# A change to a kernel

A Trainium2 kernel in Tile for eight cores. Each change is traced through the code before it is run; then its result is given, and at the end why.

## The reference

~~~python
import numpy as np
import jax
import jax.numpy as jnp
def _softmax(x, axis=-1):
    return jax.nn.softmax(x, axis=axis)
def _gelu(x):
    return jax.nn.gelu(x, approximate=True)
def _silu(x):
    return jax.nn.silu(x)
def _sigmoid(x):
    return jax.nn.sigmoid(x)
def _layernorm(x, axis=-1, eps=1e-05):
    m = jnp.mean(x, axis=axis, keepdims=True)
    v = jnp.var(x, axis=axis, keepdims=True)
    return (x - m) / jnp.sqrt(v + eps)
def _scatter_add(tgt, idx, src, axis=0):
    return tgt.at[idx].add(src)
def _segment_sum(src, seg, n):
    return jax.ops.segment_sum(src, seg, n)
kernel_name = 'mk_adaln_d1_jaxref_r8_571bf2'
def setup_float32(seed: int=0):
    np.random.seed(seed)
    _w = jnp.asarray
    def _L0_attn_setup():
        import jax, jax.numpy as jnp
        import numpy as np
        ROPE_THETA = 10000.0
        def rope(t, rot_dim):
            S = t.shape[-2]
            half = rot_dim // 2
            inv_freq = 1.0 / ROPE_THETA ** (jnp.arange(0, rot_dim, 2, dtype=jnp.float32) / rot_dim)
            freqs = jnp.arange(S, dtype=jnp.float32)[:, None] * inv_freq[None, :]
            freqs = jnp.repeat(freqs, 2, axis=-1)
            cos, sin = (jnp.cos(freqs), jnp.sin(freqs))
            t_rot, t_pass = (t[..., :rot_dim], t[..., rot_dim:])
            x = t_rot.reshape(*t_rot.shape[:-1], half, 2)
            rh = jnp.stack([-x[..., 1], x[..., 0]], axis=-1).reshape(t_rot.shape)
            t_rot = t_rot * cos + rh * sin
            return jnp.concatenate([t_rot, t_pass], axis=-1)
        def feature_map(x):
            norm = jnp.sqrt(jnp.sum(x * x, axis=-1, keepdims=True))
            return x / jnp.maximum(norm, 1e-12)
        key = jax.random.key(0)
        kx, kwi, kwo = jax.random.split(key, 3)
        B, S, D = (8, 512, 256)
        scale = 0.02
        return {'X': jax.random.normal(kx, (B, S, D), dtype=jnp.float32), 'W_in': jax.random.normal(kwi, (3 * D, D), dtype=jnp.float32) * scale, 'b_in': jnp.zeros((3 * D,), dtype=jnp.float32), 'W_out': jax.random.normal(kwo, (D, D), dtype=jnp.float32) * scale, 'b_out': jnp.zeros((D,), dtype=jnp.float32)}
    _L0_attn_in = _L0_attn_setup()
    def _L0_ffn_setup():
        import jax, jax.numpy as jnp
        import numpy as np
        E = 8
        H = 256
        F = 704
        TOPK = 2
        key = jax.random.key(0)
        ks = jax.random.split(key, 5)
        std = 0.02
        x = jax.random.normal(ks[0], (4, 256, H), dtype=jnp.float32)
        router_w = jax.random.normal(ks[1], (E, H), dtype=jnp.float32) * std
        Wg = jax.random.normal(ks[2], (E, F, H), dtype=jnp.float32) * std
        Wu = jax.random.normal(ks[3], (E, F, H), dtype=jnp.float32) * std
        Wd = jax.random.normal(ks[4], (E, H, F), dtype=jnp.float32) * std
        return {'x': x, 'router_w': router_w, 'Wg': Wg, 'Wu': Wu, 'Wd': Wd}
    _L0_ffn_in = _L0_ffn_setup()
    _L0_c = _w((lambda *s: np.random.randn(*s).astype(np.float32) * 0.05)(4, 256))
    _L0_wmod = _w((lambda *s: np.random.randn(*s).astype(np.float32) * 0.05)(256, 6 * 256) * 256 ** (-0.5))
    _d = {'L0_attn_X': _L0_attn_in['X'], 'L0_attn_W_in': _L0_attn_in['W_in'], 'L0_attn_b_in': _L0_attn_in['b_in'], 'L0_attn_W_out': _L0_attn_in['W_out'], 'L0_attn_b_out': _L0_attn_in['b_out'], 'L0_ffn_router_w': _L0_ffn_in['router_w'], 'L0_ffn_Wg': _L0_ffn_in['Wg'], 'L0_ffn_Wu': _L0_ffn_in['Wu'], 'L0_ffn_Wd': _L0_ffn_in['Wd'], 'L0_c': _L0_c, 'L0_wmod': _L0_wmod}
    _x0 = _d['L0_attn_X']
    _d['L0_attn_X'] = jax.random.normal(jax.random.fold_in(jax.random.key(0), 1), (4, 256, 256), dtype=_x0.dtype)
    del _x0
    return _d
def reference_float32(L0_attn_X, L0_attn_W_in, L0_attn_b_in, L0_attn_W_out, L0_attn_b_out, L0_ffn_router_w, L0_ffn_Wg, L0_ffn_Wu, L0_ffn_Wd, L0_c, L0_wmod):
    def _L0_attn_ref(X, W_in, b_in, W_out, b_out):
        import jax, jax.numpy as jnp
        import numpy as np
        ROPE_THETA = 10000.0
        def rope(t, rot_dim):
            S = t.shape[-2]
            half = rot_dim // 2
            inv_freq = 1.0 / ROPE_THETA ** (jnp.arange(0, rot_dim, 2, dtype=jnp.float32) / rot_dim)
            freqs = jnp.arange(S, dtype=jnp.float32)[:, None] * inv_freq[None, :]
            freqs = jnp.repeat(freqs, 2, axis=-1)
            cos, sin = (jnp.cos(freqs), jnp.sin(freqs))
            t_rot, t_pass = (t[..., :rot_dim], t[..., rot_dim:])
            x = t_rot.reshape(*t_rot.shape[:-1], half, 2)
            rh = jnp.stack([-x[..., 1], x[..., 0]], axis=-1).reshape(t_rot.shape)
            t_rot = t_rot * cos + rh * sin
            return jnp.concatenate([t_rot, t_pass], axis=-1)
        def feature_map(x):
            norm = jnp.sqrt(jnp.sum(x * x, axis=-1, keepdims=True))
            return x / jnp.maximum(norm, 1e-12)
        D = X.shape[-1]
        QKV = jnp.einsum('bsd,ed->bse', X, W_in) + b_in
        Q, K, V = jnp.split(QKV, 3, axis=-1)
        rot_dim = D // 2
        Q = rope(Q, rot_dim)
        K = rope(K, rot_dim)
        A = jnp.sum(feature_map(K) * V, axis=-2)
        Y = A[:, None, :] * Q
        Y = jnp.einsum('bsd,ed->bse', Y, W_out) + b_out
        return Y + X
    def _L0_ffn_ref(x, router_w, Wg, Wu, Wd):
        import jax, jax.numpy as jnp
        import numpy as np
        E = 8
        H = 256
        F = 704
        TOPK = 2
        orig_shape = x.shape
        xt = x.reshape(-1, orig_shape[-1])
        logits = xt @ router_w.T
        probs = jax.nn.softmax(logits, axis=-1)
        topk_w, topk_idx = jax.lax.top_k(probs, TOPK)
        topk_w = topk_w / jnp.sum(topk_w, axis=-1, keepdims=True)
        onehot = jax.nn.one_hot(topk_idx, E, dtype=topk_w.dtype)
        comb = jnp.einsum('tk,tke->te', topk_w, onehot)
        out = jnp.zeros_like(xt)
        for e in range(E):
            gate = jax.nn.silu(xt @ Wg[e].T)
            up = xt @ Wu[e].T
            out = out + gate * up @ Wd[e].T * comb[:, e:e + 1]
        return out.reshape(orig_shape)
    x = L0_attn_X
    mod = (_silu(L0_c) @ L0_wmod).reshape(L0_c.shape[0], 6, 1, -1)
    sa, ca, ga, sb, cb, gb = (mod[:, 0], mod[:, 1], mod[:, 2], mod[:, 3], mod[:, 4], mod[:, 5])
    ga = (2 * (ga >= 0) - 1) * jnp.maximum(jnp.abs(ga), 0.25)
    gb = (2 * (gb >= 0) - 1) * jnp.maximum(jnp.abs(gb), 0.25)
    h = _layernorm(x, axis=-1) * (1 + ca) + sa
    x = x + ga * _L0_attn_ref(h, L0_attn_W_in, L0_attn_b_in, L0_attn_W_out, L0_attn_b_out)
    h = _layernorm(x, axis=-1) * (1 + cb) + sb
    x = x + gb * _L0_ffn_ref(h, L0_ffn_router_w, L0_ffn_Wg, L0_ffn_Wu, L0_ffn_Wd)
    return x
_drawn_inputs = setup_float32
def setup_float32(seed=0):
    import zlib
    import numpy as np
    out = dict(_drawn_inputs(seed))
    spreads = {'L0_attn_b_in': (0.0, 0.66), 'L0_attn_b_out': (0.0, 0.348)}
    factors = {'L0_attn_W_in': 3.551,
     'L0_attn_W_out': 3.371,
     'L0_ffn_router_w': 8.0,
     'L0_ffn_Wg': 8.0,
     'L0_ffn_Wu': 8.0,
     'L0_ffn_Wd': 8.0}
    for name, (base, spread) in spreads.items():
        noise = np.random.default_rng([zlib.crc32(name.encode()), seed]).standard_normal(out[name].shape)
        drawn = base * np.exp(spread * noise) if base else spread * noise
        out[name] = jnp.asarray(drawn.astype(out[name].dtype))
    for name, factor in factors.items():
        out[name] = (out[name] * factor).astype(out[name].dtype)
    return out
def setup_inputs():
    return {k: jnp.asarray(v).astype(jnp.bfloat16) for k, v in setup_float32(0).items()}
def reference(**inputs):
    out = reference_float32(**{k: v.astype(jnp.float32) for k, v in inputs.items()})
    return jax.tree.map(lambda v: v.astype(jnp.bfloat16), out)
~~~

## The kernel

This version passes the check below.

~~~python
import numpy as np
import concourse.bass as bass
from concourse import mybir
from concourse.replica_groups import get_cc_xor_peer_info
BF = mybir.dt.bfloat16
FH = mybir.dt.float16
F32 = mybir.dt.float32
ACTF = mybir.ActivationFunctionType
ALU = mybir.AluOpType
AX = ("core_a", "core_b")
def input_shard_spec():
    return {
        "L0_attn_X": (AX, None, None),
        "L0_c": (AX, None),
        "L0_ffn_Wg": ("hbm", None, None),
        "L0_ffn_Wu": ("hbm", None, None),
        "L0_ffn_Wd": ("hbm", None, None),
    }
def _tables():
    inv = 1.0 / 10000.0 ** (np.arange(0, 128, 2, dtype=np.float64) / 128.0)
    fr = np.repeat(np.arange(256, dtype=np.float64)[:, None] * inv[None, :], 2, axis=1)
    sign = np.tile([-1.0, 1.0], 64)[None, :]
    cos, sin = np.cos(fr), np.sin(fr) * sign
    tok = lambda t: t.reshape(2, 128, 128).transpose(1, 0, 2).reshape(128, 256)
    cat = np.concatenate([np.eye(128), tok(cos), tok(sin), cos.T, sin.T], axis=1)
    return cat.astype(np.float16)
def kernel(tc, ins, outs):
    nc = tc.nc
    out = outs[0]
    X, C = ins["L0_attn_X"], ins["L0_c"]
    W_in, b_in = ins["L0_attn_W_in"], ins["L0_attn_b_in"]
    W_out, b_out = ins["L0_attn_W_out"], ins["L0_attn_b_out"]
    RW, Wg, Wu, Wd, WM = (ins["L0_ffn_router_w"], ins["L0_ffn_Wg"], ins["L0_ffn_Wu"],
                          ins["L0_ffn_Wd"], ins["L0_wmod"])
    V, S, G, T = nc.vector, nc.scalar, nc.gpsimd, nc.tensor
    tables = nc.inline_tensor(_tables(), name="const_tables")
    ET = mybir.EngineType
    with (
        tc.sbuf_pool(name="sb", bufs=1) as sb,
        tc.sbuf_pool(name="wk", bufs=3) as wk,
        tc.psum_pool(name="ps", bufs=8) as psp,
        tc.manual_schedule(engines={ET.PE, ET.Activation, ET.DVE, ET.Pool, ET.SP}),
    ):
        def ps(shape, dt=F32, name="ps"):
            return psp.tile(shape, dt, name=name, tag="ps")
        def swap(ap):
            return bass.AP(ap.tensor, ap.offset + 1, [*list(ap.ap)[:-1], [2, ap.shape[-1] // 2], [-1, 2]])
        x = sb.tile([128, 2, 256], BF, name="x")
        nc.sync.dma_start(out=x[:], in_=X[0].rearrange("(a p) d -> p a d", p=128))
        winT = sb.tile([128, 2, 768], BF, name="winT")
        nc.sync.dma_start(out=winT[:], in_=W_in[:, :], transpose=True)
        wmA = sb.tile([128, 2, 768], BF, name="wmA")
        wmB = sb.tile([128, 2, 768], BF, name="wmB")
        WMr = WM.rearrange("(k p) n -> p k n", p=128)
        S.dma_start(out=wmA[:], in_=WMr[:, :, 0:768])
        ccol = sb.tile([128, 2], BF, name="ccol")
        bocol = sb.tile([128, 2], BF, name="bocol")
        brow = sb.tile([1, 768], BF, name="brow")
        rw = sb.tile([8, 256], BF, name="rw")
        with nc.allow_non_contiguous_dma(reason="256 element vectors"):
            G.dma_start(out=ccol[:], in_=C[0].rearrange("(k p) -> p k", p=128))
            G.dma_start(out=brow[:], in_=b_in[:].rearrange("(o n) -> o n", o=1))
            G.dma_start(out=bocol[:], in_=b_out[:].rearrange("(k p) -> p k", p=128))
        tab = sb.tile([128, 1152], FH, name="tab")
        S.dma_start(out=tab[:], in_=tables[:, :])
        woutT = sb.tile([128, 2, 256], BF, name="woutT")
        nc.sync.dma_start(out=woutT[:], in_=W_out[:, :], transpose=True)
        wgT, wuT, wdT = [], [], []
        for p in range(2):
            for (lst, W, nm) in ((wgT, Wg, "wg"), (wuT, Wu, "wu")):
                t = sb.tile([128, 2, 1408], BF, name=f"{nm}T{p}")
                nc.sync.dma_start(out=t[:], in_=W[2 * p:2 * p + 2].rearrange("e f d -> (e f) d"),
                                  transpose=True)
                lst.append(t)
                if nm == "wg" and p == 0:
                    nc.sync.dma_start(out=wmB[:], in_=WMr[:, :, 768:1536])
            for q in range(2):
                e = 2 * p + q
                t = sb.tile([128, 6, 256], BF, name=f"wdT{e}")
                src = Wd[e]
                src = bass.AP(src.tensor, src.offset - 64 * q, [[704, 256], [1, 768]])
                nc.sync.dma_start(out=t[:], in_=src, transpose=True)
                wdT.append(t)
        ident = tab[:, 0:128]
        ones = sb.tile([128, 128], FH, name="ones")
        V.memset(ones[:], 1.0)
        onesr = sb.tile([1, 256], FH, name="onesr")
        V.memset(onesr[:], 1.0)
        mhalf = sb.tile([128, 2], F32, name="mhalf")
        V.memset(mhalf[:], -0.5)
        recvs = [sb.tile([128, 8, 128], F32, name=f"recv{a}") for a in range(2)]
        recv = [r[:].bitcast(BF) for r in recvs]
        V.memset(recvs[0][:], 0.0)
        two = lambda t: t.rearrange("p (i two) -> p i two", two=2)
        bqs = sb.tile([1, 128], BF, name="bqs")
        wqs = sb.tile([128, 2, 128], BF, name="wqs")
        G.tensor_copy(two(bqs[:]), swap(brow[:, 0:128]))
        for k in range(2):
            G.tensor_copy(two(wqs[:, k]), swap(winT[:, k, 0:128]))
        junk_ps = ps([128, 512], name="junk_ps")
        def warm(n, cols=512):
            for _ in range(n):
                T.matmul(junk_ps[:, 0:cols], ones[:],
                         ones[:].unsqueeze(1).to_broadcast([128, cols // 128, 128]), start=True, stop=True)
        warm(8)
        kps = ps([128, 2, 256], name="kps")
        vps = ps([128, 2, 256], name="vps")
        q1_ps = ps([128, 2, 256], name="q1")
        q2_ps = ps([128, 256], name="q2")
        for t, c0 in ((kps, 256), (vps, 512)):
            T.matmul(t[:], onesr[:, 0:128], brow[:, c0:c0 + 256].unsqueeze(1).to_broadcast([1, 2, 256]),
                     start=True, stop=False)
        T.matmul(q1_ps[:, 0], brow[:, 0:128], onesr[:], start=True, stop=False)
        T.matmul(q1_ps[:, 1], bqs[:], onesr[:], start=False, stop=False)
        T.matmul(q2_ps[:], brow[:, 128:256], onesr[:], start=True, stop=False)
        sf = sb.tile([128, 2], F32, name="sf")
        S.activation(sf[:], ccol[:], ACTF.Silu)
        shl = sb.tile([128, 2, 2], FH, name="shl")
        S.copy(shl[:, :, 0], sf[:])
        st1 = sb.tile([128, 2, 6], F32, name="st1")
        mv1 = sb.tile([128, 2, 2], F32, name="mv1")
        rs1 = sb.tile([128, 2], F32, name="rs1")
        for a in range(2):
            V.bn_stats(st1[:, a], x[:, a])
        for a in range(2):
            V.bn_aggr(mv1[:, a], st1[:, a])
        V.tensor_scalar(rs1[:], mv1[:, :, 1], 1e-5, None, ALU.add)
        G.tensor_tensor(rs1[:], rs1[:], mhalf[:], ALU.pow)
        pid = G.partition_id()
        G.dma_start(out=rw[0:4], in_=RW[bass.ds((pid % 2) * 4, 4), :])
        G.dma_start(out=rw[4:8], in_=RW[bass.ds(4 - (pid % 2) * 4, 4), :])
        G.memset(recvs[1][:], 0.0)
        V.tensor_tensor(shl[:, :, 1], sf[:], shl[:, :, 0], ALU.subtract)
        def mod_cols(w, p_):
            for j in range(6):
                for k in range(2):
                    for h in range(2):
                        T.matmul(p_[:, j:j + 1], w[:, k, j * 128:(j + 1) * 128], shl[:, k, h:h + 1],
                                 start=(j + k + h == 0), stop=(j == 5 and k + h == 2))
        def clamp(src, name):
            mag = sb.tile([128, 2], F32, name=name + "mag")
            sg = sb.tile([128, 2], F32, name=name + "sg")
            V.tensor_scalar(mag[:], src, 0.25, None, ALU.max)
            V.tensor_scalar(sg[:], src, -1.0, 0.25, ALU.mult, ALU.max)
            V.tensor_tensor(mag[:], mag[:], sg[:], ALU.max)
            V.tensor_scalar(sg[:], src, 0.0, 2.0, ALU.is_ge, ALU.mult)
            V.scalar_tensor_tensor(mag[:], sg[:], -1.0, mag[:], ALU.add, ALU.mult)
            return mag
        mcA_ps = ps([128, 6], name="mcA")
        mod_cols(wmA, mcA_ps)
        warm(1, 256)
        xh = sb.tile([128, 2, 256], FH, name="xh")
        mc1 = sb.tile([128, 6], F32, name="mc1")
        S.copy(mc1[:], mcA_ps[:])
        for a in range(2):
            V.tensor_scalar(xh[:, a], x[:, a], mv1[:, a, 0:1], rs1[:, a:a + 1], ALU.subtract, ALU.mult)
        V.tensor_scalar(mc1[:, 2:4], mc1[:, 2:4], 1.0, None, ALU.add)
        trs = [ps([128, 256], FH, name=f"tr1{k}") for k in range(2)]
        for a in range(2):
            for k in range(2):
                T.transpose(trs[k][:, a * 128:(a + 1) * 128], xh[:, a, k * 128:(k + 1) * 128], ident)
        hT = sb.tile([128, 2, 256], FH, name="hT")
        V.tensor_scalar(hT[:, 0], trs[0][:], mc1[:, 2:3], mc1[:, 0:1], ALU.mult, ALU.add)
        S.activation(hT[:, 1], trs[1][:], ACTF.Identity, bias=mc1[:, 1:2], scale=mc1[:, 3:4])
        for t, c0 in ((kps, 256), (vps, 512)):
            for k in range(2):
                for a in range(2):
                    T.matmul(t[:, a], hT[:, k, a * 128:(a + 1) * 128], winT[:, k, c0:c0 + 256],
                             start=False, stop=(k == 1 and a == 1))
        for k in range(2):
            T.matmul(q1_ps[:, 0], winT[:, k, 0:128], hT[:, k], start=False, stop=False)
            T.matmul(q1_ps[:, 1], wqs[:, k], hT[:, k], start=False, stop=(k == 1))
        for k in range(2):
            T.matmul(q2_ps[:], winT[:, k, 128:256], hT[:, k], start=False, stop=(k == 1))
        ga = clamp(mc1[:, 4:6], "ga")
        gabo = sb.tile([128, 2], F32, name="gabo")
        V.tensor_tensor(gabo[:], ga[:], bocol[:], ALU.mult)
        dg = sb.tile([128, 2, 128], FH, name="dg")
        dgb = sb.tile([128, 2, 128], FH, name="dgb")
        for k in range(2):
            V.tensor_scalar(dg[:, k], ident, ga[:, k:k + 1], None, ALU.mult)
        for k in range(2):
            S.activation(dgb[:, k], ident, ACTF.Copy, scale=gabo[:, k:k + 1])
        gr_ps = ps([128, 256], name="gr_ps")
        T.matmul(gr_ps[:], ones[:], dg[:].rearrange("p k d -> p (k d)"), start=True, stop=True)
        x2s = [ps([128, 256], name=f"x2{a}") for a in range(2)]
        for a in range(2):
            T.matmul(x2s[a][:], ident, x[:, a], start=True, stop=False)
            T.matmul(x2s[a][:], ones[:], dgb[:].rearrange("p k d -> p (k d)"), start=False, stop=False)
            for k in range(2):
                T.matmul(x2s[a][:, k * 128:(k + 1) * 128], hT[:, k, a * 128:(a + 1) * 128], dg[:, k],
                         start=False, stop=False)
        n2 = sb.tile([128, 2], F32, name="n2")
        junk = sb.tile([128, 2, 256], FH, name="junk")
        prod = sb.tile([128, 2, 256], FH, name="prod")
        t1 = sb.tile([128, 2, 128], FH, name="t1")
        t2 = sb.tile([128, 2, 128], FH, name="t2")
        kt = sb.tile([128, 2, 256], FH, name="kt")
        vt = sb.tile([128, 2, 256], FH, name="vt")
        cosK = tab[:, 128:384].rearrange("p (a d) -> p a d", a=2)
        sinK = tab[:, 384:640].rearrange("p (a i two) -> p a i two", a=2, two=2)
        grow = sb.tile([128, 256], FH, name="grow")
        S.copy(kt[:], kps[:])
        for a in range(2):
            S.activation(junk[:, a], kt[:, a], ACTF.Square, accum_out=n2[:, a:a + 1])
        S.copy(vt[:], vps[:])
        V.tensor_tensor(t1[:], kt[:, :, 0:128], cosK, ALU.mult)
        V.tensor_tensor(t2[:].rearrange("p a (i two) -> p a i two", two=2), swap(kt[:, :, 0:128]), sinK, ALU.mult)
        V.tensor_tensor(kt[:, :, 0:128], t1[:], t2[:], ALU.add)
        rnf = sb.tile([128, 2], F32, name="rnf")
        V.tensor_scalar(rnf[:], n2[:], 1e-24, None, ALU.max)
        G.tensor_tensor(rnf[:], rnf[:], mhalf[:], ALU.pow)
        V.tensor_copy(grow[:], gr_ps[:])
        V.tensor_tensor(prod[:], kt[:], vt[:], ALU.mult)
        rn = sb.tile([128, 2, 2], BF, name="rn")
        V.tensor_copy(rn[:, 0], rnf[:])
        V.tensor_tensor(rn[:, 1], rnf[:], rn[:, 0], ALU.subtract)
        A_ps = ps([128, 2], name="A")
        for d in (1, 0):
            for h in range(2):
                for a in range(2):
                    T.matmul(A_ps[:, d:d + 1], prod[:, a, d * 128:(d + 1) * 128], rn[:, h, a:a + 1],
                             start=(d == 1 and h + a == 0), stop=(d == 0 and h + a == 2))
        mcB_ps = ps([128, 6], name="mcB")
        mod_cols(wmB, mcB_ps)
        wog = sb.tile([128, 2, 256], FH, name="wog")
        V.tensor_tensor(wog[:], woutT[:], grow[:].unsqueeze(1).to_broadcast([128, 2, 256]), ALU.mult)
        qT = sb.tile([128, 2, 256], FH, name="qT")
        qs = sb.tile([128, 2, 256], FH, name="qs")
        S.copy(qs[:], q1_ps[:])
        S.copy(qT[:, 1], q2_ps[:])
        V.tensor_tensor(qs[:], qs[:], tab[:, 640:1152].rearrange("p (a d) -> p a d", a=2), ALU.mult)
        A_sb = sb.tile([128, 2], F32, name="A_sb")
        V.tensor_copy(A_sb[:], A_ps[:])
        wa = sb.tile([128, 2, 256], FH, name="wa")
        S.activation(wa[:, 1], wog[:, 1], ACTF.Copy, scale=A_sb[:, 1:2])
        V.tensor_scalar(wa[:, 0], wog[:, 0], A_sb[:, 0:1], None, ALU.mult)
        V.tensor_tensor(qT[:, 0], qs[:, 0], qs[:, 1], ALU.add)
        warm(2)
        for a in range(2):
            for k in (1, 0):
                T.matmul(x2s[a][:], qT[:, k, a * 128:(a + 1) * 128], wa[:, k],
                         start=False, stop=(k == 0))
        mc2 = sb.tile([128, 6], F32, name="mc2")
        S.copy(mc2[:], mcB_ps[:])
        rT_ps = ps([128, 2, 8], name="rT")
        for k in range(2):
            T.matmul(rT_ps[:, k], rw[:, k * 128:(k + 1) * 128], tab[0:8, 0:8], start=(k == 0), stop=(k == 1))
        rT = sb.tile([128, 2, 8], BF, name="rT_s")
        S.copy(rT[:], rT_ps[:])
        st2 = sb.tile([128, 2, 6], F32, name="st2")
        mv2 = sb.tile([128, 2, 2], F32, name="mv2")
        rs2 = sb.tile([128, 2], F32, name="rs2")
        nm2 = sb.tile([128, 2], F32, name="nm2")
        for a in range(2):
            V.bn_stats(st2[:, a], x2s[a][:])
        for a in range(2):
            V.bn_aggr(mv2[:, a], st2[:, a])
        V.tensor_scalar(rs2[:], mv2[:, :, 1], 1e-5, None, ALU.add)
        G.tensor_tensor(rs2[:], rs2[:], mhalf[:], ALU.pow)
        V.tensor_scalar(mc2[:, 2:4], mc2[:, 2:4], 1.0, None, ALU.add)
        gb = clamp(mc2[:, 4:6], "gb")
        rgb = sb.tile([128, 2], F32, name="rgb")
        V.reciprocal(rgb[:], gb[:])
        V.scalar_tensor_tensor(nm2[:], mv2[:, :, 0], -1.0, rs2[:], ALU.mult, ALU.mult)
        xhi = sb.tile([128, 2, 256], FH, name="xhi")
        S.activation(xhi[:, 1], x2s[1][:], ACTF.Identity, bias=nm2[:, 1:2], scale=rs2[:, 1:2])
        V.tensor_scalar(xhi[:, 0], x2s[0][:], mv2[:, 0, 0:1], rs2[:, 0:1], ALU.subtract, ALU.mult)
        tr2 = [ps([128, 256], FH, name=f"tr2{k}") for k in range(2)]
        warm(4)
        for a in range(2):
            for k in range(2):
                T.transpose(tr2[k][:, a * 128:(a + 1) * 128], xhi[:, a, k * 128:(k + 1) * 128], ident)
        h2T = sb.tile([128, 2, 256], FH, name="h2T")
        V.tensor_scalar(h2T[:, 0], tr2[0][:], mc2[:, 2:3], mc2[:, 0:1], ALU.mult, ALU.add)
        S.activation(h2T[:, 1], tr2[1][:], ACTF.Identity, bias=mc2[:, 1:2], scale=mc2[:, 3:4])
        segs = {}
        for e in range(4):
            base, q = 11 * (e // 2), e % 2
            for i in range(6):
                if q == 0:
                    segs.setdefault(base + i, []).append((e, i, slice(0, 128) if i < 5 else slice(0, 64)))
                else:
                    segs.setdefault(base + 5 + i, []).append((e, i, slice(0, 128) if i else slice(64, 128)))
        oacc, started = {}, set()
        left = {(e, a): 6 for e in range(4) for a in range(2)}
        acc = sb.tile([128, 2, 256], F32, name="acc")
        comb = sb.tile([128, 2, 4], F32, name="comb")
        acts = {}
        def gate_up(g):
            tiles, toks = g
            w_ = (toks.stop - toks.start)
            n = len(tiles)
            gp = ps([128, 512], name="gp")
            up = ps([128, 512], name="up")
            for (dst, w) in ((gp, wgT), (up, wuT)):
                for i, j in enumerate(tiles):
                    t, jj = w[j // 11], j % 11
                    for k in range(2):
                        T.matmul(dst[:, i * w_:(i + 1) * w_], t[:, k, jj * 128:(jj + 1) * 128], h2T[:, k, toks],
                                 start=(k == 0), stop=(k == 1))
            sg = wk.tile([128, 512], BF, name="sg")
            S.activation(sg[:, 0:n * w_], gp[:, 0:n * w_], ACTF.Silu)
            at = wk.tile([128, 512], BF, name="at")
            V.tensor_tensor(at[:, 0:n * w_], sg[:, 0:n * w_], up[:, 0:n * w_], ALU.mult)
            acts[g] = at
        def down(g):
            tiles, toks = g
            w_ = (toks.stop - toks.start)
            at = acts.pop(g)
            for i, j in enumerate(tiles):
                for (e, idx, rows) in segs[j]:
                    key = e if e < 2 else 2 + toks.start // 128
                    for a in range(toks.start // 128, toks.stop // 128):
                        okey = (e, -1) if e < 2 else (e, a)
                        if okey not in oacc:
                            oacc[okey] = ps([128, 512], name="oacc")
                        left[e, a] -= 1
                        o_ = oacc[okey][:, a * 256:(a + 1) * 256]
                        c0 = i * w_ + a * 128 - toks.start
                        T.matmul(o_, at[rows, c0:c0 + 128], wdT[e][rows, idx, :],
                                 start=(okey not in started), stop=(left[e, a] == 0 and (e > 1 or a == 1)))
                        started.add(okey)
                        if left[e, a] == 0 and (e > 1 or a == 1):
                            for a_ in ((a,) if e > 1 else (0, 1)):
                                V.scalar_tensor_tensor(acc[:, a_], oacc[okey][:, a_ * 256:(a_ + 1) * 256],
                                                       comb[:, a_, e:e + 1], acc[:, a_], ALU.mult, ALU.add)
        both = slice(0, 256)
        groups = [((2 * g, 2 * g + 1), both) for g in range(5)] + [((10,), both)]
        for a in range(2):
            sl = slice(a * 128, (a + 1) * 128)
            groups += [((11, 12, 13, 14), sl), ((15, 16, 17, 18), sl), ((19, 20, 21), sl)]
        gate_up(groups[0])
        lg_ps = ps([128, 2, 8], name="lg")
        for a in range(2):
            for k in range(2):
                T.matmul(lg_ps[:, a, :], h2T[:, k, a * 128:(a + 1) * 128], rT[:, k, :],
                         start=(a + k == 0), stop=(a + k == 2))
        dgB = sb.tile([128, 2, 2, 128], FH, name="dgB")
        for h, s_ in enumerate((gb, rgb)):
            for k in range(2):
                V.tensor_scalar(dgB[:, h, k], ident, s_[:, k:k + 1], None, ALU.mult)
        gbr_ps = ps([128, 512], name="gbr")
        T.matmul(gbr_ps[:], ones[:], dgB[:].rearrange("p h k d -> p (h k d)"), start=True, stop=True)
        gbr = sb.tile([128, 2, 256], F32, name="gbr_s")
        S.copy(gbr[:], gbr_ps[:].rearrange("p (h d) -> p h d", h=2))
        lg = sb.tile([128, 2, 8], F32, name="lg_s")
        top = sb.tile([128, 2, 8], F32, name="top")
        mid = sb.tile([128, 2], F32, name="mid")
        th = sb.tile([128, 2, 4], F32, name="th")
        sel = sb.tile([128, 2, 4], F32, name="sel")
        V.tensor_copy(lg[:], lg_ps[:])
        for a in range(2):
            V.max(top[:, a], lg[:, a, 0:8])
        V.tensor_tensor(mid[:], top[:, :, 0], top[:, :, 1], ALU.add)
        V.tensor_scalar(mid[:], mid[:], -0.5, None, ALU.mult)
        for a in range(2):
            S.activation(th[:, a], lg[:, a, 0:4], ACTF.Tanh, bias=mid[:, a:a + 1])
            V.tensor_scalar(sel[:, a], lg[:, a, 0:4], top[:, a, 1:2], 0.5, ALU.is_ge, ALU.mult)
        V.scalar_tensor_tensor(comb[:], th[:], 1.0, sel[:], ALU.add, ALU.mult)
        for a in range(2):
            V.scalar_tensor_tensor(acc[:, a], x2s[a][:], 0.5, gbr[:, 1], ALU.mult, ALU.mult)
        y = [sb.tile([128, 256], BF, name=f"y{a}") for a in range(2)]
        o = sb.tile([128, 2, 4, 256], BF, name="o")
        def gather(cc, a):
            s_ = cc.sems[a]
            V.tensor_tensor(y[a][:], acc[:, a], gbr[:, 0], ALU.mult)
            for arm in tc.SwitchCoreId([ET.Pool], n=128):
                r = arm.logical % 8
                info = get_cc_xor_peer_info(arm.logical, r)
                cc.remote_dma(recv[a][:, r], y[a][:], remote_sem=s_,
                              pid=info.peer_pid, routing_id=info.peer_routing_id,
                              dma_engine_mask=info.peer_dma_mask)
                if r == 0:
                    total = sum(bin(get_cc_xor_peer_info(arm.logical + q, q).peer_dma_mask).count("1")
                                for q in range(8))
                    cc.wait_inc(s_, total, acquire=[recvs[a][:]])
        def finish(a):
            for h in range(2):
                rr = recv[a][:, 4 * h:4 * h + 4].rearrange("p (b two) d -> p b two d", two=2)
                V.tensor_add(o[:, a, 2 * h:2 * h + 2], rr[:, :, 0], rr[:, :, 1])
                nc.sync.dma_start(out=out[2 * h:2 * h + 2, a * 128:(a + 1) * 128, :].rearrange("b p d -> p b d"),
                                  in_=o[:, a, 2 * h:2 * h + 2])
        for i, g in enumerate(groups[1:9]):
            gate_up(g)
            down(groups[i])
        gate_up(groups[9])
        down(groups[8])
        with tc.collective(replica_groups=[list(range(8))], shared_outs=[r[:] for r in recvs], sems=2) as cc:
            gather(cc, 0)
            for i in (10, 11):
                gate_up(groups[i])
                down(groups[i - 1])
            down(groups[11])
            finish(0)
            gather(cc, 1)
            finish(1)
~~~

## The check

Each version is built for the chip and then run in the instruction-level simulator with its race detector on. The run must end, and the outputs must be finite and agree with the reference within bounds. A version can fail by a data race, a semaphore race, a deadlock, NaN or inf, wrong values, a read of memory that it has not written, or a refusal by the build. The simulator fills memory that was never written with NaN and refuses most reads of bytes that still belong to an earlier tile. Tile gives a tile its slot at its first write; tiles of one tag take their slots in the order in which the code first writes them, while other ready work may be reordered; a deadlock over slots is found when the kernel is built. The race detector takes semaphore waits and drains, with what follows from them, as order. Queue order serves between TensorE's matmuls and transposes, except in the row-tile case below; on another engine it does not order a compute instruction's write after an earlier compute instruction's read, whatever the distance. It also counts as data races, when nothing orders them, two engines on one PSUM bank and 32-partition quadrant, reads included; two matmuls from different row tiles of one tiling mode into one bank and quadrant; and two Pool instructions in which different Q7 cores both read or both write the same 16 partitions, the cores being counted from each operand's start partition. A wait on an engine's compute instruction covers its earlier compute instructions. Most reads of SBUF or PSUM bytes last written under another tensor's name are refused, padding included.

## Change 1, to the kernel above

~~~diff
--- before.py
+++ after.py
@@ -47,22 +47,27 @@
             return bass.AP(ap.tensor, ap.offset + 1, [*list(ap.ap)[:-1], [2, ap.shape[-1] // 2], [-1, 2]])
         x = sb.tile([128, 2, 256], BF, name="x")
         nc.sync.dma_start(out=x[:], in_=X[0].rearrange("(a p) d -> p a d", p=128))
-        winT = sb.tile([128, 2, 768], BF, name="winT")
-        nc.sync.dma_start(out=winT[:], in_=W_in[:, :], transpose=True)
-        wmA = sb.tile([128, 2, 768], BF, name="wmA")
-        wmB = sb.tile([128, 2, 768], BF, name="wmB")
-        WMr = WM.rearrange("(k p) n -> p k n", p=128)
-        S.dma_start(out=wmA[:], in_=WMr[:, :, 0:768])
         ccol = sb.tile([128, 2], BF, name="ccol")
         bocol = sb.tile([128, 2], BF, name="bocol")
         brow = sb.tile([1, 768], BF, name="brow")
         rw = sb.tile([8, 256], BF, name="rw")
         with nc.allow_non_contiguous_dma(reason="256 element vectors"):
             G.dma_start(out=ccol[:], in_=C[0].rearrange("(k p) -> p k", p=128))
-            G.dma_start(out=brow[:], in_=b_in[:].rearrange("(o n) -> o n", o=1))
             G.dma_start(out=bocol[:], in_=b_out[:].rearrange("(k p) -> p k", p=128))
+        nc.sync.dma_start(out=brow[:], in_=b_in[:].rearrange("(o n) -> o n", o=1))
         tab = sb.tile([128, 1152], FH, name="tab")
-        S.dma_start(out=tab[:], in_=tables[:, :])
+        nc.sync.dma_start(out=tab[:, 0:128], in_=tables[:, 0:128])
+        wmA = sb.tile([128, 2, 768], BF, name="wmA")
+        wmB = sb.tile([128, 2, 768], BF, name="wmB")
+        WMr = WM.rearrange("(k p) n -> p k n", p=128)
+        nc.sync.dma_start(out=wmA[:], in_=WMr[:, :, 0:768])
+        winT = sb.tile([128, 2, 768], BF, name="winT")
+        nc.sync.dma_start(out=winT[:], in_=W_in[:, :], transpose=True)
+        warm_in = sb.tile([1, 1], F32, name="warm_in")
+        V.memset(warm_in[:], 0.0)
+        warm_out = sb.tile([1, 1], F32, name="warm_out")
+        S.activation(warm_out[:], warm_in[:], ACTF.Silu)
+        S.dma_start(out=tab[:, 128:1152], in_=tables[:, 128:1152])
         woutT = sb.tile([128, 2, 256], BF, name="woutT")
         nc.sync.dma_start(out=woutT[:], in_=W_out[:, :], transpose=True)
         wgT, wuT, wdT = [], [], []
@@ -92,27 +97,22 @@
         recv = [r[:].bitcast(BF) for r in recvs]
         V.memset(recvs[0][:], 0.0)
         two = lambda t: t.rearrange("p (i two) -> p i two", two=2)
-        bqs = sb.tile([1, 128], BF, name="bqs")
-        wqs = sb.tile([128, 2, 128], BF, name="wqs")
-        G.tensor_copy(two(bqs[:]), swap(brow[:, 0:128]))
-        for k in range(2):
-            G.tensor_copy(two(wqs[:, k]), swap(winT[:, k, 0:128]))
         junk_ps = ps([128, 512], name="junk_ps")
         def warm(n, cols=512):
             for _ in range(n):
                 T.matmul(junk_ps[:, 0:cols], ones[:],
                          ones[:].unsqueeze(1).to_broadcast([128, cols // 128, 128]), start=True, stop=True)
-        warm(8)
-        kps = ps([128, 2, 256], name="kps")
-        vps = ps([128, 2, 256], name="vps")
+        warm(6)
+        kvs = [ps([128, 512], name=f"kv{a}") for a in range(2)]
         q1_ps = ps([128, 2, 256], name="q1")
         q2_ps = ps([128, 256], name="q2")
-        for t, c0 in ((kps, 256), (vps, 512)):
-            T.matmul(t[:], onesr[:, 0:128], brow[:, c0:c0 + 256].unsqueeze(1).to_broadcast([1, 2, 256]),
-                     start=True, stop=False)
+        for a in range(2):
+            T.matmul(kvs[a][:], onesr[:, 0:128], brow[:, 256:768], start=True, stop=False)
+        T.matmul(q2_ps[:], brow[:, 128:256], onesr[:], start=True, stop=False)
+        bqs = sb.tile([1, 128], BF, name="bqs")
+        G.tensor_copy(two(bqs[:]), swap(brow[:, 0:128]))
         T.matmul(q1_ps[:, 0], brow[:, 0:128], onesr[:], start=True, stop=False)
         T.matmul(q1_ps[:, 1], bqs[:], onesr[:], start=False, stop=False)
-        T.matmul(q2_ps[:], brow[:, 128:256], onesr[:], start=True, stop=False)
         sf = sb.tile([128, 2], F32, name="sf")
         S.activation(sf[:], ccol[:], ACTF.Silu)
         shl = sb.tile([128, 2, 2], FH, name="shl")
@@ -120,76 +120,71 @@
         st1 = sb.tile([128, 2, 6], F32, name="st1")
         mv1 = sb.tile([128, 2, 2], F32, name="mv1")
         rs1 = sb.tile([128, 2], F32, name="rs1")
+        xh = sb.tile([128, 2, 256], FH, name="xh")
         for a in range(2):
             V.bn_stats(st1[:, a], x[:, a])
-        for a in range(2):
             V.bn_aggr(mv1[:, a], st1[:, a])
-        V.tensor_scalar(rs1[:], mv1[:, :, 1], 1e-5, None, ALU.add)
-        G.tensor_tensor(rs1[:], rs1[:], mhalf[:], ALU.pow)
+            V.tensor_scalar(rs1[:, a:a + 1], mv1[:, a, 1:2], 1e-5, None, ALU.add)
+            G.tensor_tensor(rs1[:, a:a + 1], rs1[:, a:a + 1], mhalf[:, 0:1], ALU.pow)
+        for a in range(2):
+            V.tensor_scalar(xh[:, a], x[:, a], mv1[:, a, 0:1], rs1[:, a:a + 1], ALU.subtract, ALU.mult)
+        V.tensor_tensor(shl[:, :, 1], sf[:], shl[:, :, 0], ALU.subtract)
+        wqs = sb.tile([128, 2, 128], BF, name="wqs")
+        for k in range(2):
+            G.tensor_copy(two(wqs[:, k]), swap(winT[:, k, 0:128]))
         pid = G.partition_id()
         G.dma_start(out=rw[0:4], in_=RW[bass.ds((pid % 2) * 4, 4), :])
         G.dma_start(out=rw[4:8], in_=RW[bass.ds(4 - (pid % 2) * 4, 4), :])
-        G.memset(recvs[1][:], 0.0)
-        V.tensor_tensor(shl[:, :, 1], sf[:], shl[:, :, 0], ALU.subtract)
-        def mod_cols(w, p_):
-            for j in range(6):
+        misc = ps([128, 512], name="misc")
+        def mod_cols(w, c0, js, halves):
+            n = len(js) * 2 * halves
+            i = 0
+            for j in js:
                 for k in range(2):
-                    for h in range(2):
-                        T.matmul(p_[:, j:j + 1], w[:, k, j * 128:(j + 1) * 128], shl[:, k, h:h + 1],
-                                 start=(j + k + h == 0), stop=(j == 5 and k + h == 2))
+                    for h in range(halves):
+                        T.matmul(misc[:, c0 + j:c0 + j + 1], w[:, k, j * 128:(j + 1) * 128], shl[:, k, h:h + 1],
+                                 start=(i == 0), stop=(i == n - 1))
+                        i += 1
         def clamp(src, name):
             mag = sb.tile([128, 2], F32, name=name + "mag")
             sg = sb.tile([128, 2], F32, name=name + "sg")
+            sn = sb.tile([128, 2], F32, name=name + "sn")
             V.tensor_scalar(mag[:], src, 0.25, None, ALU.max)
             V.tensor_scalar(sg[:], src, -1.0, 0.25, ALU.mult, ALU.max)
+            V.tensor_scalar(sn[:], src, 0.0, 2.0, ALU.is_ge, ALU.mult)
             V.tensor_tensor(mag[:], mag[:], sg[:], ALU.max)
-            V.tensor_scalar(sg[:], src, 0.0, 2.0, ALU.is_ge, ALU.mult)
-            V.scalar_tensor_tensor(mag[:], sg[:], -1.0, mag[:], ALU.add, ALU.mult)
+            V.scalar_tensor_tensor(mag[:], sn[:], -1.0, mag[:], ALU.add, ALU.mult)
             return mag
-        mcA_ps = ps([128, 6], name="mcA")
-        mod_cols(wmA, mcA_ps)
-        warm(1, 256)
-        xh = sb.tile([128, 2, 256], FH, name="xh")
+        mod_cols(wmA, 0, range(4), 1)
         mc1 = sb.tile([128, 6], F32, name="mc1")
-        S.copy(mc1[:], mcA_ps[:])
-        for a in range(2):
-            V.tensor_scalar(xh[:, a], x[:, a], mv1[:, a, 0:1], rs1[:, a:a + 1], ALU.subtract, ALU.mult)
+        S.copy(mc1[:, 0:4], misc[:, 0:4])
         V.tensor_scalar(mc1[:, 2:4], mc1[:, 2:4], 1.0, None, ALU.add)
         trs = [ps([128, 256], FH, name=f"tr1{k}") for k in range(2)]
         for a in range(2):
             for k in range(2):
                 T.transpose(trs[k][:, a * 128:(a + 1) * 128], xh[:, a, k * 128:(k + 1) * 128], ident)
+        mod_cols(wmA, 0, (4, 5), 2)
+        warm(1)
         hT = sb.tile([128, 2, 256], FH, name="hT")
         V.tensor_scalar(hT[:, 0], trs[0][:], mc1[:, 2:3], mc1[:, 0:1], ALU.mult, ALU.add)
         S.activation(hT[:, 1], trs[1][:], ACTF.Identity, bias=mc1[:, 1:2], scale=mc1[:, 3:4])
-        for t, c0 in ((kps, 256), (vps, 512)):
-            for k in range(2):
-                for a in range(2):
-                    T.matmul(t[:, a], hT[:, k, a * 128:(a + 1) * 128], winT[:, k, c0:c0 + 256],
-                             start=False, stop=(k == 1 and a == 1))
+        for a in range(2):
+            for k in range(2):
+                T.matmul(kvs[a][:], hT[:, k, a * 128:(a + 1) * 128], winT[:, k, 256:768],
+                         start=False, stop=(k == 1))
         for k in range(2):
             T.matmul(q1_ps[:, 0], winT[:, k, 0:128], hT[:, k], start=False, stop=False)
             T.matmul(q1_ps[:, 1], wqs[:, k], hT[:, k], start=False, stop=(k == 1))
         for k in range(2):
             T.matmul(q2_ps[:], winT[:, k, 128:256], hT[:, k], start=False, stop=(k == 1))
+        S.copy(mc1[:, 4:6], misc[:, 4:6])
         ga = clamp(mc1[:, 4:6], "ga")
         gabo = sb.tile([128, 2], F32, name="gabo")
-        V.tensor_tensor(gabo[:], ga[:], bocol[:], ALU.mult)
+        G.tensor_tensor(gabo[:], ga[:], bocol[:], ALU.mult)
         dg = sb.tile([128, 2, 128], FH, name="dg")
         dgb = sb.tile([128, 2, 128], FH, name="dgb")
         for k in range(2):
-            V.tensor_scalar(dg[:, k], ident, ga[:, k:k + 1], None, ALU.mult)
-        for k in range(2):
-            S.activation(dgb[:, k], ident, ACTF.Copy, scale=gabo[:, k:k + 1])
-        gr_ps = ps([128, 256], name="gr_ps")
-        T.matmul(gr_ps[:], ones[:], dg[:].rearrange("p k d -> p (k d)"), start=True, stop=True)
-        x2s = [ps([128, 256], name=f"x2{a}") for a in range(2)]
-        for a in range(2):
-            T.matmul(x2s[a][:], ident, x[:, a], start=True, stop=False)
-            T.matmul(x2s[a][:], ones[:], dgb[:].rearrange("p k d -> p (k d)"), start=False, stop=False)
-            for k in range(2):
-                T.matmul(x2s[a][:, k * 128:(k + 1) * 128], hT[:, k, a * 128:(a + 1) * 128], dg[:, k],
-                         start=False, stop=False)
+            G.tensor_scalar(dgb[:, k], ident, gabo[:, k:k + 1], None, ALU.mult)
         n2 = sb.tile([128, 2], F32, name="n2")
         junk = sb.tile([128, 2, 256], FH, name="junk")
         prod = sb.tile([128, 2, 256], FH, name="prod")
@@ -199,78 +194,95 @@
         vt = sb.tile([128, 2, 256], FH, name="vt")
         cosK = tab[:, 128:384].rearrange("p (a d) -> p a d", a=2)
         sinK = tab[:, 384:640].rearrange("p (a i two) -> p a i two", a=2, two=2)
-        grow = sb.tile([128, 256], FH, name="grow")
-        S.copy(kt[:], kps[:])
+        S.copy(kt[:, 0], kvs[0][:, 0:256])
+        for k in range(2):
+            V.tensor_scalar(dg[:, k], ident, ga[:, k:k + 1], None, ALU.mult)
+        V.tensor_copy(kt[:, 1], kvs[1][:, 0:256])
         for a in range(2):
             S.activation(junk[:, a], kt[:, a], ACTF.Square, accum_out=n2[:, a:a + 1])
-        S.copy(vt[:], vps[:])
+        S.copy(vt[:, 0], kvs[0][:, 256:512])
         V.tensor_tensor(t1[:], kt[:, :, 0:128], cosK, ALU.mult)
         V.tensor_tensor(t2[:].rearrange("p a (i two) -> p a i two", two=2), swap(kt[:, :, 0:128]), sinK, ALU.mult)
-        V.tensor_tensor(kt[:, :, 0:128], t1[:], t2[:], ALU.add)
         rnf = sb.tile([128, 2], F32, name="rnf")
         V.tensor_scalar(rnf[:], n2[:], 1e-24, None, ALU.max)
         G.tensor_tensor(rnf[:], rnf[:], mhalf[:], ALU.pow)
-        V.tensor_copy(grow[:], gr_ps[:])
-        V.tensor_tensor(prod[:], kt[:], vt[:], ALU.mult)
-        rn = sb.tile([128, 2, 2], BF, name="rn")
-        V.tensor_copy(rn[:, 0], rnf[:])
-        V.tensor_tensor(rn[:, 1], rnf[:], rn[:, 0], ALU.subtract)
-        A_ps = ps([128, 2], name="A")
-        for d in (1, 0):
-            for h in range(2):
-                for a in range(2):
-                    T.matmul(A_ps[:, d:d + 1], prod[:, a, d * 128:(d + 1) * 128], rn[:, h, a:a + 1],
-                             start=(d == 1 and h + a == 0), stop=(d == 0 and h + a == 2))
-        mcB_ps = ps([128, 6], name="mcB")
-        mod_cols(wmB, mcB_ps)
-        wog = sb.tile([128, 2, 256], FH, name="wog")
-        V.tensor_tensor(wog[:], woutT[:], grow[:].unsqueeze(1).to_broadcast([128, 2, 256]), ALU.mult)
+        V.tensor_tensor(kt[:, :, 0:128], t1[:], t2[:], ALU.add)
+        V.tensor_copy(vt[:, 1], kvs[1][:, 256:512])
         qT = sb.tile([128, 2, 256], FH, name="qT")
         qs = sb.tile([128, 2, 256], FH, name="qs")
         S.copy(qs[:], q1_ps[:])
         S.copy(qT[:, 1], q2_ps[:])
+        T.matmul(misc[:, 256:512], ones[:], dg[:].rearrange("p k d -> p (k d)"), start=True, stop=True)
+        x2s = [ps([128, 256], name=f"x2{a}") for a in range(2)]
+        for a in range(2):
+            T.matmul(x2s[a][:], ident, x[:, a], start=True, stop=False)
+            for k in range(2):
+                T.matmul(x2s[a][:, k * 128:(k + 1) * 128], hT[:, k, a * 128:(a + 1) * 128], dg[:, k],
+                         start=False, stop=False)
+        mod_cols(wmB, 8, range(6), 2)
+        for a in range(2):
+            T.matmul(x2s[a][:], ones[:], dgb[:].rearrange("p k d -> p (k d)"), start=False, stop=False)
+        for k in range(2):
+            T.matmul(misc[:, 32 + 8 * k:40 + 8 * k], rw[:, k * 128:(k + 1) * 128], tab[0:8, 0:8],
+                     start=(k == 0), stop=(k == 1))
+        grow = sb.tile([128, 256], FH, name="grow")
+        S.copy(grow[:], misc[:, 256:512])
+        mc2 = sb.tile([128, 6], F32, name="mc2")
+        S.copy(mc2[:], misc[:, 8:14])
+        rT = sb.tile([128, 2, 8], BF, name="rT_s")
+        S.copy(rT[:], misc[:, 32:48].rearrange("p (k e) -> p k e", k=2))
+        V.tensor_tensor(prod[:], kt[:], vt[:], ALU.mult)
         V.tensor_tensor(qs[:], qs[:], tab[:, 640:1152].rearrange("p (a d) -> p a d", a=2), ALU.mult)
+        rn = sb.tile([128, 2, 2], BF, name="rn")
+        V.tensor_copy(rn[:, 0], rnf[:])
+        V.tensor_tensor(rn[:, 1], rnf[:], rn[:, 0], ALU.subtract)
+        wog = sb.tile([128, 2, 256], FH, name="wog")
+        V.tensor_tensor(wog[:], woutT[:], grow[:].unsqueeze(1).to_broadcast([128, 2, 256]), ALU.mult)
+        V.tensor_tensor(qT[:, 0], qs[:, 0], qs[:, 1], ALU.add)
+        A_ps = misc[:, 16:18]
+        for d in range(2):
+            for h in range(2):
+                for a in range(2):
+                    T.matmul(A_ps[:, d:d + 1], prod[:, a, d * 128:(d + 1) * 128], rn[:, h, a:a + 1],
+                             start=(d + h + a == 0), stop=(d + h + a == 3))
         A_sb = sb.tile([128, 2], F32, name="A_sb")
         V.tensor_copy(A_sb[:], A_ps[:])
         wa = sb.tile([128, 2, 256], FH, name="wa")
-        S.activation(wa[:, 1], wog[:, 1], ACTF.Copy, scale=A_sb[:, 1:2])
-        V.tensor_scalar(wa[:, 0], wog[:, 0], A_sb[:, 0:1], None, ALU.mult)
-        V.tensor_tensor(qT[:, 0], qs[:, 0], qs[:, 1], ALU.add)
-        warm(2)
-        for a in range(2):
-            for k in (1, 0):
+        for k in range(2):
+            V.tensor_scalar(wa[:, k], wog[:, k], A_sb[:, k:k + 1], None, ALU.mult)
+        warm(2, 256)
+        for a in range(2):
+            for k in range(2):
                 T.matmul(x2s[a][:], qT[:, k, a * 128:(a + 1) * 128], wa[:, k],
-                         start=False, stop=(k == 0))
-        mc2 = sb.tile([128, 6], F32, name="mc2")
-        S.copy(mc2[:], mcB_ps[:])
-        rT_ps = ps([128, 2, 8], name="rT")
-        for k in range(2):
-            T.matmul(rT_ps[:, k], rw[:, k * 128:(k + 1) * 128], tab[0:8, 0:8], start=(k == 0), stop=(k == 1))
-        rT = sb.tile([128, 2, 8], BF, name="rT_s")
-        S.copy(rT[:], rT_ps[:])
+                         start=False, stop=(k == 1))
         st2 = sb.tile([128, 2, 6], F32, name="st2")
         mv2 = sb.tile([128, 2, 2], F32, name="mv2")
         rs2 = sb.tile([128, 2], F32, name="rs2")
         nm2 = sb.tile([128, 2], F32, name="nm2")
         for a in range(2):
             V.bn_stats(st2[:, a], x2s[a][:])
-        for a in range(2):
             V.bn_aggr(mv2[:, a], st2[:, a])
-        V.tensor_scalar(rs2[:], mv2[:, :, 1], 1e-5, None, ALU.add)
-        G.tensor_tensor(rs2[:], rs2[:], mhalf[:], ALU.pow)
+            V.tensor_scalar(rs2[:, a:a + 1], mv2[:, a, 1:2], 1e-5, None, ALU.add)
+            G.tensor_tensor(rs2[:, a:a + 1], rs2[:, a:a + 1], mhalf[:, 0:1], ALU.pow)
         V.tensor_scalar(mc2[:, 2:4], mc2[:, 2:4], 1.0, None, ALU.add)
         gb = clamp(mc2[:, 4:6], "gb")
         rgb = sb.tile([128, 2], F32, name="rgb")
         V.reciprocal(rgb[:], gb[:])
-        V.scalar_tensor_tensor(nm2[:], mv2[:, :, 0], -1.0, rs2[:], ALU.mult, ALU.mult)
         xhi = sb.tile([128, 2, 256], FH, name="xhi")
+        V.tensor_scalar(xhi[:, 0], x2s[0][:], mv2[:, 0, 0:1], rs2[:, 0:1], ALU.subtract, ALU.mult)
+        V.scalar_tensor_tensor(nm2[:, 1:2], mv2[:, 1, 0:1], -1.0, rs2[:, 1:2], ALU.mult, ALU.mult)
         S.activation(xhi[:, 1], x2s[1][:], ACTF.Identity, bias=nm2[:, 1:2], scale=rs2[:, 1:2])
-        V.tensor_scalar(xhi[:, 0], x2s[0][:], mv2[:, 0, 0:1], rs2[:, 0:1], ALU.subtract, ALU.mult)
+        dgB = sb.tile([128, 2, 2, 128], FH, name="dgB")
+        for h, s_ in enumerate((gb, rgb)):
+            for k in range(2):
+                G.tensor_scalar(dgB[:, h, k], ident, s_[:, k:k + 1], None, ALU.mult)
+        G.memset(recvs[1][:], 0.0)
         tr2 = [ps([128, 256], FH, name=f"tr2{k}") for k in range(2)]
-        warm(4)
+        warm(9)
         for a in range(2):
             for k in range(2):
                 T.transpose(tr2[k][:, a * 128:(a + 1) * 128], xhi[:, a, k * 128:(k + 1) * 128], ident)
+        warm(1)
         h2T = sb.tile([128, 2, 256], FH, name="h2T")
         V.tensor_scalar(h2T[:, 0], tr2[0][:], mc2[:, 2:3], mc2[:, 0:1], ALU.mult, ALU.add)
         S.activation(h2T[:, 1], tr2[1][:], ACTF.Identity, bias=mc2[:, 1:2], scale=mc2[:, 3:4])
@@ -330,26 +342,19 @@
         for a in range(2):
             sl = slice(a * 128, (a + 1) * 128)
             groups += [((11, 12, 13, 14), sl), ((15, 16, 17, 18), sl), ((19, 20, 21), sl)]
+        for a in range(2):
+            for k in range(2):
+                T.matmul(misc[:, 64 + 8 * a:72 + 8 * a], h2T[:, k, a * 128:(a + 1) * 128], rT[:, k, :],
+                         start=(a + k == 0), stop=(a + k == 2))
+        lg = sb.tile([128, 2, 8], F32, name="lg_s")
+        V.tensor_copy(lg[:], misc[:, 64:80].rearrange("p (a e) -> p a e", a=2))
         gate_up(groups[0])
-        lg_ps = ps([128, 2, 8], name="lg")
-        for a in range(2):
-            for k in range(2):
-                T.matmul(lg_ps[:, a, :], h2T[:, k, a * 128:(a + 1) * 128], rT[:, k, :],
-                         start=(a + k == 0), stop=(a + k == 2))
-        dgB = sb.tile([128, 2, 2, 128], FH, name="dgB")
-        for h, s_ in enumerate((gb, rgb)):
-            for k in range(2):
-                V.tensor_scalar(dgB[:, h, k], ident, s_[:, k:k + 1], None, ALU.mult)
-        gbr_ps = ps([128, 512], name="gbr")
-        T.matmul(gbr_ps[:], ones[:], dgB[:].rearrange("p h k d -> p (h k d)"), start=True, stop=True)
-        gbr = sb.tile([128, 2, 256], F32, name="gbr_s")
-        S.copy(gbr[:], gbr_ps[:].rearrange("p (h d) -> p h d", h=2))
-        lg = sb.tile([128, 2, 8], F32, name="lg_s")
+        gate_up(groups[1])
+        T.matmul(misc[:, 0:512], ones[:], dgB[:].rearrange("p h k d -> p (h k d)"), start=True, stop=True)
         top = sb.tile([128, 2, 8], F32, name="top")
         mid = sb.tile([128, 2], F32, name="mid")
         th = sb.tile([128, 2, 4], F32, name="th")
         sel = sb.tile([128, 2, 4], F32, name="sel")
-        V.tensor_copy(lg[:], lg_ps[:])
         for a in range(2):
             V.max(top[:, a], lg[:, a, 0:8])
         V.tensor_tensor(mid[:], top[:, :, 0], top[:, :, 1], ALU.add)
@@ -358,6 +363,8 @@
             S.activation(th[:, a], lg[:, a, 0:4], ACTF.Tanh, bias=mid[:, a:a + 1])
             V.tensor_scalar(sel[:, a], lg[:, a, 0:4], top[:, a, 1:2], 0.5, ALU.is_ge, ALU.mult)
         V.scalar_tensor_tensor(comb[:], th[:], 1.0, sel[:], ALU.add, ALU.mult)
+        gbr = sb.tile([128, 2, 256], F32, name="gbr_s")
+        S.copy(gbr[:], misc[:].rearrange("p (h d) -> p h d", h=2))
         for a in range(2):
             V.scalar_tensor_tensor(acc[:, a], x2s[a][:], 0.5, gbr[:, 1], ALU.mult, ALU.mult)
         y = [sb.tile([128, 256], BF, name=f"y{a}") for a in range(2)]
@@ -381,9 +388,10 @@
                 V.tensor_add(o[:, a, 2 * h:2 * h + 2], rr[:, :, 0], rr[:, :, 1])
                 nc.sync.dma_start(out=out[2 * h:2 * h + 2, a * 128:(a + 1) * 128, :].rearrange("b p d -> p b d"),
                                   in_=o[:, a, 2 * h:2 * h + 2])
-        for i, g in enumerate(groups[1:9]):
-            gate_up(g)
-            down(groups[i])
+        down(groups[0])
+        for i in range(2, 9):
+            gate_up(groups[i])
+            down(groups[i - 1])
         gate_up(groups[9])
         down(groups[8])
         with tc.collective(replica_groups=[list(range(8))], shared_outs=[r[:] for r in recvs], sems=2) as cc:
~~~

### Trace

1. Hunks in order.
 - Loads: `brow`, `wmA` and `tab[:, 0:128]` go to the SP queue and `tab[:, 128:1152]` to ACT. `winT` is issued later. `warm_in` and `warm_out` are new.
 - PSUM: `kps`/`vps` become `kvs[a]`, [128, 512] each. `bqs` moves and `warm(8)` becomes `warm(6)`.
 - First norm: `rs1` is computed per `a`, `xh` moves up, and `wqs` moves down. `misc` replaces `mcA`, `gr_ps`, `mcB`, `rT`, `A`, `lg` and `gbr`. `mod_cols` takes `c0, js, halves`, and `clamp` gains `sn`.
 - Attention: `gabo` and `dgb` move to Pool. `kt`/`vt` copies are split between ACT and DVE, and the x2 matmuls are reordered.
 - Second norm: work is per `a`, `dgB` and the `recvs[1]` memset run on Pool, and the warm counts change.
 - FFN: logits come before `gate_up(groups[0])`, two gate_ups come before the gbr matmul, and the down loop is shifted.

2. Loads. Does every read byte have a writer? `ident` is `tab[:, 0:128]` and the router transpose reads `tab[0:8, 0:8]`, both inside the SP piece. `cosK`, `sinK` and 640:1152 lie in the ACT piece. `wmB` is still allocated before the loop that loads it. `brow` is a contiguous row, so leaving the non-contiguous context costs nothing. `warm_in` is memset before its activation, and `warm_out` is never read. All transposes stay on SP, so no second transposing stream appears. Closed.

3. PSUM slots, eight under tag `ps`. First writes: junk, kv0, kv1, q2, q1, misc, tr10, tr11, which makes eight. The next are x20 and x21, after `hT` has read both tr1 tiles and after the kv and q copies, all earlier in program order. Could PE wait on something behind it? Those readers need only PE work already issued. Then tr20 and tr21 join junk, misc, x20 and x21: six live. Then gp0/up0 make eight. gp1/up1 need two slots: junk ends at `warm(1)`, and tr2 ends at `h2T`, both earlier. The live set is then misc, x20, x21 and four gate/up tiles, seven. The first `oacc` in `down(groups[0])` makes eight, and by then gp0/up0 also have their readers issued, as do misc (the gbr copy) and x2s (`acc`). No cycle.

4. Flags in the shared bank `misc`. The Trainium skill's PSUM page says a starting matmul clears the written bits of the whole 2 KiB bank in the written quadrants, keeps the data, and that a non-starting write onto a clear bit overwrites. By hand:
 - `mod_cols(wmA, 0, range(4), 1)`: n = 8, start at i = 0, stop at i = 7. Column 1 at k=0 meets a clear bit and overwrites; k=1 adds.
 - `(4, 5)` with halves 2: n = 8, start at column 4. Columns 0:4 lose bits but are complete.
 - gr at 256:512, one complete matmul.
 - `mod_cols(wmB, 8, range(6), 2)`: n = 24, columns 8..13.
 - rT: 32:40 starts, 40:48 overwrites under clear bits, stop at k=1.
 - A at 16, 17: start at d+h+a = 0; d=0 adds three more; d=1 first overwrites column 17; stop at sum 3, reached only at the last.
 - logits at 64:80: a=0 starts, a=1,k=0 overwrites 72:80, stop at sum 2, the last.
 - gbr over all 512.
 No open partial sum is crossed by another start in this bank; x2s stay open, but in other banks.

5. Is any `misc` data overwritten before its reader? `mc1[:, 0:4]` is copied from columns 0:4 and `mc1[:, 4:6]` from 4:6. gr depends on `dg`, which depends on the latter copy. `grow`, `mc2` and `rT` read 256:512, 8:14 and 32:48, disjoint from later groups until gbr. `lg` is read before the gbr matmul in program order, and `A_sb` before the logits.

6. Bank collisions on `misc`: ACT reads 0:4 while PE later writes 4, 5; ACT and DVE both read it at different points. All accesses are through one tile, so the tracker that serializes different engines on a bank within a tensor orders them. Between PE instructions queue order serves: the K=8 router matmul starts at partition 0, as the K=128 ones do, so it is not another row tile of the same mode. Elsewhere ACT reads kv0, tr11, tr21 and x21, DVE reads kv1, tr10, tr20 and x20: separate banks.

7. Layout of `kvs`: `brow[:, 256:768]` and `winT[:, k, 256:768]` both put K at 0:256 and V at 256:512, matching `kvs[a][:, 0:256]` and `[:, 256:512]`. One output is 512 fp32, exactly one bank. Each has its bias start, then k=0, then k=1 with stop.

8. New Pool operands: `gabo`, `dgb`, `dgB`, `rs1[:, a:a + 1]` and `rs2[:, a:a + 1]`, with the inputs `ga`, `bocol`, `ident`, `gb`, `rgb` and `mhalf[:, 0:1]`, are all SBUF, so the skill's ban on Pool touching PSUM is not met. All start at partition 0, so each Q7 core keeps its own partitions. `gabo` into `dgb` is a dependency through a tile, which gets its wait. DVE writes column 1 of `rs1` while Pool works on column 0: disjoint words.

9. In-place hazards: `kt[:, :, 0:128]` is rewritten after ACT's Square of unrotated `kt`; both are tracked accesses, and rotation preserves the norm. `nm2[:, 0]` is never written, but only `nm2[:, 1:2]` is read. `mc1` columns 4:6 are unwritten at the `+1`, which touches only 2:4.

10. Values: dropping the low half for shift and scale leaves about 2^-11 relative error on modulations near 0.001, negligible beside 1. `clamp` with `sn` gives (2·[src≥0] − 1)·max(|src|, 0.25). The x2 sum has the same terms.

11. Tail. Downs: 0, then i = 2..8 gives 1..7, then 8, followed by the unchanged rest. `acc` is initialised before `down(groups[0])`. At most two `at` tiles exist: at0 and at1 before down 0, then one in, one out. The `recvs[1]` memset still precedes the collective naming it in `shared_outs`.

12. Forecast: no fault is found. The riskiest access is ACT's read of `misc[:, 256:512]` after two later groups started in that bank; it is closed by starts clearing bits and not data, with all writes disjoint. A pass is expected.

Verdict before the run: it passes the check (chance of passing: 88 in 100).

### Result

The version passed the check.

## Why change 1 passed

A near version gave wrong values:

~~~text
AssertionError: relative error 1.184427e+00 > 2e-2
assert 1.184427066968914 < 0.02
~~~

From that version to this one:

~~~diff
--- before.py
+++ after.py
@@ -347,13 +347,13 @@
                 T.matmul(misc[:, 64 + 8 * a:72 + 8 * a], h2T[:, k, a * 128:(a + 1) * 128], rT[:, k, :],
                          start=(a + k == 0), stop=(a + k == 2))
+        lg = sb.tile([128, 2, 8], F32, name="lg_s")
+        V.tensor_copy(lg[:], misc[:, 64:80].rearrange("p (a e) -> p a e", a=2))
         gate_up(groups[0])
         gate_up(groups[1])
         T.matmul(misc[:, 0:512], ones[:], dgB[:].rearrange("p h k d -> p (h k d)"), start=True, stop=True)
-        lg = sb.tile([128, 2, 8], F32, name="lg_s")
         top = sb.tile([128, 2, 8], F32, name="top")
         mid = sb.tile([128, 2], F32, name="mid")
         th = sb.tile([128, 2, 4], F32, name="th")
         sel = sb.tile([128, 2, 4], F32, name="sel")
-        V.tensor_copy(lg[:], misc[:, 64:80].rearrange("p (a e) -> p a e", a=2))
         for a in range(2):
             V.max(top[:, a], lg[:, a, 0:8])
~~~

The place most easily broken is the shared bank `misc`, where the logits in columns 64:80 sit under the later broadcast `T.matmul(misc[:, 0:512], ones[:], dgB[:]...)`, which overwrites all 512 columns. In the passing version `V.tensor_copy(lg[:], misc[:, 64:80]...)` stands before that matmul in the code, so the dependency tracking makes the matmul wait until the logits have been read.

The near version differs only in having that copy after the matmul. There the tracked order is equally well kept, but it is the wrong one: `lg` receives columns 64:80 of the broadcast of `gb`. All tokens of one 128-token half then get the same eight clamped gate values as logits, those of features 64:72 for `a = 0` and of 72:80 for `a = 1`, so `top`, `mid`, `th`, `sel` and `comb` choose and weigh experts from them. The result is finite, nothing races, and the run reports `relative error 1.184427e+00 > 2e-2`.

The deciding rule comes from the code and the language's tracking: a read returns the last write before it in program order. The PSUM skill page adds why the earlier groups in `misc` are harmless: a starting matmul clears written bits over the bank, not data, and those groups use disjoint columns and finish before the next starts. The broadcast is the one write that covers everyone's columns.

On a chip. No chip run of this version is shown, and a pass in the simulator leaves that open.

The trace in hindsight. The forecast was right. Step 5 decided it: "`lg` is read before the gbr matmul in program order" is exactly the order that the near version lacks. Step 12 named a different access, the read of `misc[:, 256:512]`, as the riskiest; that read is safe as stated. Step 4's counts recompute: 8, 8 and 24 matmuls, the A stop only at d+h+a = 3, the logits stop only at a+k = 2. Step 3's doubt about slots and step 6's about bank collisions are settled for the simulator by the pass. One sentence of step 6 is false: it gives x21 to ACT and only x20 to DVE, but DVE also reads x21, in `V.bn_stats(st2[:, a], x2s[a][:])` and in the initialisation of `acc`, so the two engines do share that bank. These reads are through one tile, so the tracking that step 6 names for `misc` orders them too. The conclusions of the other steps hold.

To carry over. When several small PSUM tiles are merged into one bank, list for each column range its last reader and check that this reader stands in the code before any later matmul that covers those columns; tracked dependencies preserve a wrong order as faithfully as a right one.
